# A change to a kernel

A Trainium2 kernel in raw Bass. Each change is traced through the code before it is run; then its result is given, and at the end why.

## The inputs

From the reference program:

~~~python
kernel_name = 'mk_vit_tower_d1_tok_img768_r4_a7be16'
~~~

The reference program's inputs, by name, type and shape:

~~~text
x: float32 [64, 3, 224, 224]
L0_tok_ln1_g: float32 [768]
L0_tok_ln1_b: float32 [768]
L0_tok_W: float32 [768, 192]
L0_tok_b: float32 [192]
L0_tok_ln2_g: float32 [192]
L0_tok_ln2_b: float32 [192]
L0_attn_w_qkv: float32 [576, 192]
L0_attn_b_qkv: float32 [576]
L0_attn_w_proj: float32 [192, 192]
L0_attn_b_proj: float32 [192]
L0_ffn_ln1_g: float32 [192]
L0_ffn_ln1_b: float32 [192]
L0_ffn_in_w: float32 [576, 192]
L0_ffn_in_b: float32 [576]
L0_ffn_out_w: float32 [192, 192]
L0_ffn_out_b: float32 [192]
L0_ffn_mlp_w1: float32 [192, 768]
L0_ffn_mlp_b1: float32 [768]
L0_ffn_mlp_w2: float32 [768, 192]
L0_ffn_mlp_b2: float32 [192]
L0_ffn_ln2_g: float32 [192]
L0_ffn_ln2_b: float32 [192]
L0_ffn_gate_w: float32 [4, 192]
L0_ffn_gate_b: float32 [4]
L0_ffn_exp_w1: float32 [4, 192, 768]
L0_ffn_exp_b1: float32 [4, 768]
L0_ffn_exp_w2: float32 [4, 768, 192]
L0_ffn_exp_b2: float32 [4, 192]
~~~

## The kernel

This version passes the check below. Parts that the changes do not touch are left out, as marked.

~~~python
import itertools
from contextlib import ExitStack
import concourse.bass as bass
from concourse import mybir
ALU = mybir.AluOpType
ACT = mybir.ActivationFunctionType
AX = mybir.AxisListType
F32 = mybir.dt.float32
F16 = mybir.dt.float16
EPS = 1e-5
WSCALE = 16.0
RSQRT_OPS = 2
COUNT_NAMES = itertools.count()
def wait(eng, sem, value):
    if not isinstance(value, int) or value > 0:
        eng.wait_ge(sem, value)
# ... lines 17 to 23 left out
        for sem, value in counts:
# ... lines 25 to 29 left out
        for sem, value in known:
            wait(eng, sem, value)
def attention_phase(nc, block, layers, patch_args, heads=12):
    n_tok, dim = layers[0][0].shape
    name = "a"
    NL = len(layers)
# ... lines 36 to 39 left out
    NU = NL * UL
# ... lines 41 to 43 left out
    tail = dim - 128
# ... lines 45 to 60 left out
        return nc.dram_tensor(f"{name}_{label}", shape, dt, kind="Internal").ap()
    qk_scr = scratch("qk", (2, 2, 3, dim, unit_t), F16)
    inv_scr = scratch("recip", (SUMS, half_t), F32)
    with ExitStack() as ctx:
        def sb(label, shape, dt):
            return ctx.enter_context(nc.sbuf_tensor(f"{name}_{label}", shape, dt))
        def ps(label, shape, dt=F32):
            return ctx.enter_context(nc.psum_tensor(f"{name}_{label}", shape, dt))
        def sem(label):
            return ctx.enter_context(nc.semaphore(f"{name}_{label}"))
# ... lines 71 to 76 left out
        ident = sb("ident", [128, 128], F32)
        lo_mask = sb("lo_mask", [128, 1], F32)
# ... lines 79 to 84 left out
        wf = sb("wf", [128, 2, 3 * dim], F32)
        wh = [sb(f"wh{i}", [128, 2, 3 * dim], F16) for i in range(NL)]
        wl = [sb(f"wl{i}", [128, 2, 3 * dim], F16) for i in range(NL)]
# ... lines 88 to 96 left out
        gcol = sb("gcol", [128, 2], F32)
        bcol = sb("bcol", [128, 2], F32)
# ... lines 99 to 101 left out
        mv = sb("mv", [half_t, 4, 2], F32)
# ... lines 103 to 118 left out
        w_in = [sem(f"w_in{i}") for i in range(NL)]
# ... lines 120 to 131 left out
        xn_s = sem("xn_s")
# ... lines 133 to 173 left out
        USES = {
# ... lines 175 to 178 left out
        def last_reader(use, step):
            order = [u for u in USES if BANK[u] == BANK[use]]
            for back in range(1, 4 * len(order)):
                at = order.index(use) - back
                _, kind, s, per_unit, this = USES[order[at % len(order)]]
# ... lines 184 to 394 left out
        def gpsimd_program(pool, patches):
# ... lines 396 to 437 left out
            def scale_tokens(u, b, layer):
                at, var = scale_ops(u, layer), mv[:, :, 1]
                scale, shift = scales[b], shifts[b]
# ... lines 441 to 459 left out
            def norm_tokens(u, b, layer):
                at, n, scale, shift = scale_ops(u, layer), 1 + layer, scales[b], shifts[b]
# ... lines 462 to 495 left out
        def scalar_program(act, patches):
# ... lines 497 to 618 left out
            def high_rows(u, b, m, layer):
                for which in range(2):
                    wait(act, scr_s[which], 64 * (u - 1))
                wait(act, qk_s, QB * u + m + 1)
                act.activation(qkh[b][:, m, :], misc[BANK[f"QK{m}"]][:, 0:unit_t], ACT.Identity,
                               bias=bq16[layer][:, m:m + 1]).then_inc(qh_s, 1)
# ... lines 625 to 647 left out
        def vector_program(dve, patches):
# ... lines 649 to 820 left out
            def low_rows(u, b, m, layer):
                for which in range(2):
                    wait(dve, scr_s[which], 64 * (u - 1))
                wait(dve, qh_s, QB * u + m + 1)
                dve.scalar_tensor_tensor(out=qkl[b][:, m, :], in0=misc[BANK[f"QK{m}"]][:, 0:unit_t],
                                         scalar=bq16[layer][:, m:m + 1], in1=qkh[b][:, m, :],
                                         op0=ALU.add, op1=ALU.subtract).then_inc(ql_s, 1)
# ... lines 828 to 838 left out
        def tensor_program(pe, patches):
# ... lines 840 to 852 left out
            def bias_products():
                pe.wait_ge(w_f[1], W_READY[1])
                for m in range(QB):
                    cs = slice(m * 128, (m + 1) * 128)
# ... lines 857 to 999 left out
            def rows(bank, u, b, m, layer):
                wait(pe, xl_s, 2 * (u + 1))
                cs = slice(m * 128, (m + 1) * 128)
# ... lines 1003 to 1015 left out
            def turn_rows(bank, u, part):
                if part == 0:
                    wait(pe, xn_s, NORM * u + 4)
                else:
                    wait(pe, xn_s, NORM * (u + 1))
                for t in range(4):
                    at = bank[:, t * half_t:(t + 1) * half_t]
                    if part == 0:
                        ins = pe.transpose(at, xn[:, t, 0:128], ident[0:half_t, 0:half_t])
                    else:
                        ins = pe.transpose(at, xn[:, t, 128:256], ident[0:half_t, 0:half_t])
                ins.then_inc(xt_s, 1)
# ... lines 1028 to 1090 left out
        ins = pe.matmul(out, lhs, rhs, start=(i == 0), stop=(i == len(terms) - 1))
    return ins
def tokenize_phase(nc, outer, block, img, dst, ln1_g, ln1_b, w, bias, ln2_g, ln2_b, told,
# ... lines 1094 to 1099 left out
    R = G_IMG * G_ROWS
# ... lines 1101 to 1104 left out
    feats, dim = w.shape
    KT = feats // 128
    line = patch * side
    UPG = cols // 2
    NU = n_groups * UPG
    half = feats // 2
    assert n_img % G_IMG == 0 and KT % 2 == 0
    with ExitStack() as ctx:
        def sb(label, shape, dt):
            return ctx.enter_context(nc.sbuf_tensor(f"t_{label}", shape, dt))
        def ps(label, shape, dt=F32):
            return ctx.enter_context(nc.psum_tensor(f"t_{label}", shape, dt))
        def sem(label):
            return outer.enter_context(nc.semaphore(f"t_{label}"))
        rows = [nc.alloc_sbuf_tensor_at("t_rows0", [R, chans, line], F32, offset=told["rows0"]), sb("rows1", [R, chans, line], F32)]
        ident = sb("ident", [128, 128], F32)
        ones = sb("ones", [128, R], F32)
        wraw = sb("wraw", [128, KT, dim], F32)
        wf = sb("wf", [128, KT, dim], F32)
        wh = sb("wh", [128, KT, dim], F16)
        wl = sb("wl", [128, KT, dim], F16)
        gcol = sb("gcol", [128, KT], F32)
        bcol = sb("bcol", [128, KT], F32)
        g16 = sb("g16", [128, KT], F32)
# ... lines 1129 to 1138 left out
        mv = [sb(f"mv{i}", [R, 4, 2], F32) for i in range(2)]
        rstd = [sb(f"rstd{i}", [R, 4], F32) for i in range(3)]
# ... lines 1141 to 1152 left out
        consts, w_in, col_in, row_in, w_ok, bp_s = sem("consts"), sem("w_in"), sem("col_in"), sem("row_in"), sem("w_ok"), sem("bp_s")
        rows_in = [sem(f"rows_in{i}") for i in range(2)]
        st_s, mv_s, norm_s = sem("st_s"), sem("mv_s"), sem("norm_s")
        xn_s, tr_s, xh_s, xl_s = sem("xn_s"), sem("tr_s"), sem("xh_s"), sem("xl_s")
# ... lines 1157 to 1207 left out
        def _(pool):
# ... lines 1209 to 1224 left out
            def step(s, kinds):
# ... lines 1226 to 1231 left out
                if "A" in kinds or "C" in kinds:
                    at = NORM * (s - FIRST)
                    cs = slice(0 if "A" in kinds else 2, 4 if "C" in kinds else 2)
# ... lines 1235 to 1250 left out
        def _(act):
# ... lines 1252 to 1266 left out
            def step(s, kinds):
                if "B" in kinds:
# ... lines 1269 to 1271 left out
                    for t in range(2):
                        wait(act, norm_s, NORM * (u + 1))
                        wait(act, tr_s, 2 * (u - 1) + t + 1)
                        act.activation(xn[t][:].rearrange("r (a x) -> r a x", x=patch), patches(rows[gb], 2 * v + t), ACT.Identity,
                                       scale=rstd[u % 3][:, t:t + 1], bias=shift[u % 3][:, t:t + 1]).then_inc(xn_s, 1)
# ... lines 1277 to 1282 left out
            def normalise(u, b):
                wait(act, norm_s, NORM * (u - FIRST + 1))
                wait(act, out_s[u % YN], 16 * (u // YN))
                for t in range(2):
                    act.activation(yn[u % YN][:, t, :], yp[b][0:R, t * dim:(t + 1) * dim], ACT.Identity,
                                   scale=rstd[u % 3][:, 2 + t:3 + t], bias=shift[u % 3][:, 2 + t:3 + t]).then_inc(yn_s, 1)
# ... lines 1289 to 1344 left out
        def _(pe):
# ... lines 1346 to 1352 left out
            def step(s, kinds):
# ... lines 1354 to 1362 left out
                if "C" in kinds:
                    u, b = s, s % 2
                    for t in range(2):
# ... lines 1366 to 1368 left out
                        ins = products(pe, yp[b][0:R, t * dim:(t + 1) * dim],
                                       [(x[b][t][:, k, :], m[:, k, :]) for k in range(KT) for x, m in ((xh, wh), (xh, wl), (xl, wh))]
# ... lines 1371 to 1373 left out
def ffn_phase(nc, x3, h1, out, mlp, experts, ln_g, ln_b, gate_w, gate_b):
    n_tok, dim = x3.shape
    hid = mlp[0].shape[1]
    n_exp = experts[0].shape[0]
    NF = n_exp + 1
    P = 128
    T = 2 * P
    NU = n_tok // T
    CH = hid // P
    tail = dim - P
    MLP = n_exp
    LAYERS = [n_exp, 0, 1, 2, 3]
# ... lines 1386 to 1392 stand in the diff
    first_unit = [sum(sizes[:b]) for b in range(len(sizes))]
    NB = len(sizes)
    assert sum(sizes) == NU and n_exp == 4 and n_tok % T == 0 and CH == 6
    assert all(u % RING + n <= RING for u, n in zip(first_unit, sizes))
# ... lines 1397 to 1399 left out
    w1s = [experts[0][e] for e in range(n_exp)] + [mlp[0]]
    w2s = [experts[2][e] for e in range(n_exp)] + [mlp[2]]
# ... lines 1402 to 1408 stand in the diff
        def sem(label):
            return ctx.enter_context(nc.semaphore(f"f_{label}"))
        ident = sb("ident", [P, P], F32)
        lo_mask = sb("lo_mask", [P, 1], F32)
        row_mask = sb("row_mask", [P, 1], F32)
        ones = sb("ones", [P, P], F16)
        before = sb("before", [P, P], F16)
        w1f = [sb(f"w1f{i}", [P, 2, hid], F32) for i in range(2)]
        w2f = [sb(f"w2f{i}", [P, CH, dim], F32) for i in range(2)]
        w1h = sb("w1h", [P, NF, 2, hid], F16)
        w1l = sb("w1l", [P, NF, 2, hid], F16)
        w2h = sb("w2h", [P, NF, CH, dim], F16)
        w2l = sb("w2l", [P, NF, CH, dim], F16)
        b1c = sb("b1c", [P, NF, CH], F32)
        b2f = sb("b2f", [P, NF, dim], F32)
        b2h = sb("b2h", [P, NF, dim], F16)
        b2r = sb("b2r", [P, NF, dim], F16)
# ... lines 1426 to 1430 left out
        gcol = sb("gcol", [P, 2], F32)
        bcol = sb("bcol", [P, 2], F32)
# ... lines 1433 to 1439 stand in the diff
        place = sb("place", [P, T], F32)
        id_col = sb("id_col", [P, 4], F16)
        tile_no = sb("tile_no", [P, NT], F32)
# ... lines 1443 to 1447 left out
        x4 = [sb(f"x4_{i}", [P, 2, dim], F32) for i in range(3)]
        acc = [sb(f"acc{i}", [P, 2, dim], F32) for i in range(3)]
        stats = sb("stats", [P, 2, 6], F32)
# ... lines 1451 to 1457 stand in the diff
        hl = [sb(f"hl{i}", [P, CH, T], F16) for i in range(2)]
        lg = sb("lg", [P, BMAX, n_exp], F32)
# ... lines 1460 to 1470 left out
        idxf = sb("idxf", [P, BMAX, 2], F32)
        free_no = sb("free_no", [P, 4, n_exp], F32)
# ... lines 1473 to 1479 stand in the diff
        pad_at = sb("pad_at", [P, n_exp], I32)
# ... lines 1481 to 1485 left out
        past = sb("past", [P, n_exp, NT], F32)
        expert_f = sb("expert_f", [P, NT], F32)
# ... lines 1488 to 1503 stand in the diff
        small_in = sem("small_in")
        b1_in = sem("b1_in")
        w_sc = sem("w_sc")
        w_hi = sem("w_hi")
        w_lo = sem("w_lo")
# ... lines 1509 to 1525 left out
        xn_s = sem("xn_s")
        tm_s = sem("tm_s")
# ... lines 1528 to 1535 left out
        sc_s = [sem(f"sc_s{i}") for i in range(4)]
# ... lines 1537 to 1541 left out
        mine_s = sem("mine_s")
# ... lines 1543 to 1552 stand in the diff
        ehl_s = sem("ehl_s")
# ... lines 1554 to 1557 left out
        XN, PRE, POST = 3, 11, 6
# ... lines 1559 to 1564 left out
        W_DMAS = 4
        n_small = 2 * NF - 1 + 2 + 2 * 3
        N_CONST = 27
        def prep_step(n):
            return 3 * n
        @block.sync
        def _(sp):
            def load_weights(n):
# ... lines 1573 to 1578 stand in the diff
                sp.dma_start(w2f[n % 2][:], w2s[f].rearrange("(c p) e -> p c e", p=P)).then_inc(w_in[n % 2], 16)
# ... lines 1580 to 1588 left out
            for f in [MLP, *range(n_exp)]:
                sp.dma_start(b1c[:, f, :], b1s[f].rearrange("(c p) -> p c", p=P), allow_slow_non_contiguous=True).then_inc(b1_in if f == MLP else small_in, 16)
            load_unit(1)
            sp.wait_ge(consts, 4)
            for f in range(NF):
                sp.dma_start(b2f[0:2, f, :], b2s[f].partition_broadcast(2)).then_inc(small_in, 16)
            sp.dma_start(graw[:], gate_w).then_inc(small_in, 16)
            sp.dma_start(gb[:], gate_b.partition_broadcast(P)).then_inc(small_in, 16)
            for col, vec in ((gcol, ln_g), (bcol, ln_b)):
                v = vec.rearrange("(p o) -> p o", o=1)
                sp.dma_start(col[:, 0:1], v[0:P]).then_inc(small_in, 16)
                for part in range(2):
                    sp.dma_start(col[part * tail:(part + 1) * tail, 1:2], v[P:dim]).then_inc(small_in, 16)
            load_weights(1)
            sp.wait_ge(consts, N_CONST)
            for k in range(SPARE):
                at = n_exp * CAP + k * T
                sp.dma_start(listed[at:at + T, :].rearrange("(t p) d -> p t d", p=P), zrows[:]).then_inc(zero_s, 16)
            def store(u):
                wait(sp, acc_s, u + 1)
                wait(sp, out_s, 16 * u)
                sp.dma_start(o_rows[:, 2 * u:2 * u + 2, :], acc[u % 3][:]).then_inc(out_s, 16)
            for s in range(NU + 2):
                if s + 2 < NU:
                    load_unit(s + 2)
                for n in range(2, NF):
                    if s == prep_step(n) - 2:
                        load_weights(n)
                if s >= 2:
                    store(s - 2)
            sp.wait_ge(tab_s, PADS_READY)
            for e in range(n_exp):
                at = sp.value_load(pad_at[0:1, e:e + 1], min_val=0, max_val=n_exp * CAP - T)
                sp.dma_start(listed[bass.ds(at, T), :].rearrange("(t p) d -> p t d", p=P), padrows[:, e]).then_inc(pad_s, 16)
            sp.wait_ge(pad_s, 16 * n_exp)
            sp.wait_ge(zero_s, 16 * SPARE)
            for j in range(4):
                sp.wait_ge(sc_s[j], 16 * NU)
# ... lines 1627 to 1635 stand in the diff
        def _(pool):
            pool.memset(ident[:], 0.0).then_inc(consts, 1)
            pool.memset(lo_mask[:], -1.0).then_inc(consts, 1)
            pool.wait_ge(consts, 2)
            pool.affine_select(out=ident[:], in_=ident[:], compare_op=ALU.not_equal, fill=1.0, base=0,
                               pattern=[[-1, P]], channel_multiplier=1).then_inc(consts, 1)
            pool.memset(lo_mask[0:64, :], 0.0).then_inc(first_s, 1)
# ... lines 1643 to 1652 left out
            pool.memset(zrows[:], 0.0).then_inc(consts, 1)
            pool.memset(zero16[:], 0.0).then_inc(consts, 1)
            pool.memset(xr[:], 0.0).then_inc(consts, 1)
            pool.memset(padrows[:], 0.0).then_inc(consts, 1)
# ... lines 1657 to 1666 left out
            pool.iota(zrows[:, :, ID], pattern=[[P, 2]], base=0, channel_multiplier=1, allow_small_or_imprecise_dtypes=True).then_inc(consts, 1)
            pool.iota(choice[:], pattern=[[1, 2], [0, n_exp]], base=0, channel_multiplier=0, allow_small_or_imprecise_dtypes=True).then_inc(consts, 1)
            pool.iota(region[:], pattern=[[CAP, n_exp]], base=0, channel_multiplier=0, allow_small_or_imprecise_dtypes=True).then_inc(consts, 1)
            pool.iota(expert_no[:], pattern=[[1, n_exp]], base=0, channel_multiplier=0, allow_small_or_imprecise_dtypes=True).then_inc(consts, 1)
            pool.iota(place[:], pattern=[[1, T]], base=0, channel_multiplier=0, allow_small_or_imprecise_dtypes=True).then_inc(consts, 1)
            pool.iota(tile_no[:], pattern=[[1, NT]], base=0, channel_multiplier=0, allow_small_or_imprecise_dtypes=True).then_inc(consts, 1)
            pool.iota(unit_ends[:], pattern=[[T, NU]], base=0, channel_multiplier=0, allow_small_or_imprecise_dtypes=True).then_inc(consts, 1)
            def scatter(u, tiles):
                b = batch_of[u]
                wait(pool, idx_s, b + 1)
                for t in tiles:
                    for c in range(2):
                        j = 2 * t + c
                        wait(pool, sc_s[j], 16 * u)
                        pool.indirect_dma_start(listed, bass.IndirectOffsetOnAxis(ap=idx[b % 4][:, 2 * (u - first_unit[b]) + t, c:c + 1], axis=0),
                                                xr[:, 2 * (u % RING) + t, :], None).then_inc(sc_s[j], 16)
            done = 0
            for s in range(NU + 6):
                due = done < NU and first_unit[batch_of[done]] + sizes[batch_of[done]] - 1 <= s - 6
                if due:
                    scatter(done, (0,))
                if 2 <= s < NU + 2:
                    u = s - 2
                    wait(pool, mv_s, 2 * (u + 1))
                    wait(pool, xn_s, XN * u)
                    rsqrt(pool, rsqrt_s, u * RSQRT_OPS, mv[:, :, 1], rstd[:], eps[:], minus_half[:])
# ... lines 1693 to 1702 left out
            for i in range(NT):
# ... lines 1704 to 1707 left out
                for t in range(2):
                    pool.indirect_dma_start(out, bass.IndirectOffsetOnAxis(ap=idg[i % 3][:, t:t + 1], axis=0), yo[i % 3][:, t, :], None,
                                            compute_op=ALU.add).then_inc(add_s[t], 16)
        @block.scalar
        def _(act):
# ... lines 1713 to 1725 stand in the diff
                wait(act, p1_s, 3 * (u - 1))
                act.copy(mh[u % 2][:].rearrange("p a t -> p (a t)"), tx[:, 0:2 * T]).then_inc(mh_s, 1)
            def hidden(u, pair):
# ... lines 1729 to 1733 left out
                for c in (2 * pair, 2 * pair + 1):
# ... lines 1735 to 1740 stand in the diff
                for part in range(2):
                    act.activation(xf[:, part, :], tm[:, part * T:(part + 1) * T], ACT.Identity,
                                   scale=gcol[:, part:part + 1], bias=bcol[:, part:part + 1]).then_inc(xf_s, 1)
# ... lines 1744 to 1746 left out
            for s in range(NU + 6):
                if 1 <= s <= NU:
                    hidden(s - 1, 2)
                for n in range(1, NF):
                    if s == prep_step(n):
                        high_parts(n)
# ... lines 1753 to 1758 stand in the diff
                if s < NU:
# ... lines 1760 to 1762 left out
                if s - 5 in batch_end:
                    b = batch_end[s - 5]
# ... lines 1765 to 1776 stand in the diff
                wait(act, ehl_s, q - 2)
                for c in (2 * pair, 2 * pair + 1):
# ... lines 1779 to 1793 stand in the diff
            def small_parts():
# ... lines 1795 to 1799 left out
                dve.scalar_tensor_tensor(out=b2r[:], in0=b2h[:], scalar=row_mask[:, 0:1], in1=b2f[:],
                                         op0=ALU.mult, op1=ALU.add).then_inc(g_f, 1)
# ... lines 1802 to 1811 stand in the diff
                dve.tensor_tensor(ml[u % 2][:, 0, :], tx[:, 0:T], mh[u % 2][:, 0, :], ALU.subtract).then_inc(ml_s, 1)
                dve.scalar_tensor_tensor(out=ml[u % 2][:, 1, :], in0=mh[u % 2][:, 1, :], scalar=lo_mask[:, 0:1], in1=tx[:, T:2 * T],
                                         op0=ALU.mult, op1=ALU.add).then_inc(ml_s, 1)
            def low_hidden(u, pair):
                if pair == 0:
                    wait(dve, p2_s, 2 * (u - 1))
                wait(dve, hh_s, CH * u + 2 * (pair + 1))
                wait(dve, hf_s, CH * u + 2 * (pair + 1))
                dve.tensor_tensor(hl[u % 2][:, 2 * pair:2 * pair + 2, :], hf[pair][:], hh[u % 2][:, 2 * pair:2 * pair + 2, :],
                                  ALU.subtract).then_inc(hl_s, 1)
            def residual(u):
                wait(dve, p2_s, 2 * (u + 1))
                wait(dve, xn_s, XN * (u - 2))
                wait(dve, x_in[u % 4], 48 * (u // 4 + 1))
                dve.scalar_tensor_tensor(out=x4[u % 3][:], in0=p2[u % 2][:, 0:2 * dim].rearrange("p (t d) -> p t d", t=2),
                                         scalar=1.0 / WSCALE, in1=xin[u % 4][:, :, 0:dim],
                                         op0=ALU.mult, op1=ALU.add).then_inc(x4_s, 1)
                dve.wait_ge(x4_s, u + 1)
                for t in range(2):
                    dve.bn_stats(stats[:, t, :], x4[u % 3][:, t, :]).then_inc(st_s, 1)
                wait(dve, rsqrt_s, RSQRT_OPS * u)
                wait(dve, out_s, 16 * (u - 2))
                dve.tensor_tensor(acc[u % 3][:], x4[u % 3][:], hres[u % 4][:], ALU.add).then_inc(acc_s, 1)
                dve.wait_ge(st_s, 2 * (u + 1))
                dve.memset(spacer[:], 0.0)
# ... lines 1837 to 1855 stand in the diff
                m, at = 2 * sizes[b], PRE * b
# ... lines 1857 to 1864 left out
                dve.tensor_tensor(ge[:, 0:m], ge[:, 0:m], below[:].unsqueeze(1).to_broadcast(four), ALU.mult).then_inc(route, 1)
                dve.tensor_tensor(gt[:, 0:m], gt[:, 0:m], above[:].unsqueeze(1).to_broadcast(four), ALU.mult).then_inc(route, 1)
# ... lines 1867 to 1877 left out
                dve.scalar_tensor_tensor(out=clg[:, 0:m], in0=rank[:, 0:m], scalar=2.0, in1=lg[:, 0:m], op0=ALU.is_lt, op1=ALU.mult).then_inc(route, 1)
# ... lines 1879 to 1881 left out
                dve.scalar_tensor_tensor(out=dlg[:, 0:m], in0=csum[:, 0:m].to_broadcast([P, m, n_exp]), scalar=-0.5, in1=lg[:, 0:m],
                                         op0=ALU.mult, op1=ALU.add).then_inc(route, 1)
# ... lines 1884 to 1913 left out
            def free_marks(k):
                e, t = k // 4, k % 4
                wait(dve, freed_s, k - 3)
                dve.tensor_scalar(free_oh[k % 4][:], place[:], free_no[:, t, e:e + 1], None, ALU.is_equal).then_inc(mark_s, 1)
# ... lines 1918 to 1923 left out
            for s in range(NU + 7):
# ... lines 1925 to 1930 left out
                for n in range(1, NF):
                    if s == prep_step(n):
# ... lines 1933 to 1939 left out
                if s < NU:
# ... lines 1941 to 1946 stand in the diff
                        free_numbers()
# ... lines 1948 to 1956 left out
            steps = [P, n_exp, NT]
            dve.wait_ge(idx_s, NB)
            dve.tensor_tensor(count[:], last, region[:], ALU.subtract).then_inc(tab_s, 1)
            dve.tensor_copy(pad_at[:], last).then_inc(tab_s, 1)
            dve.wait_ge(free_s, 4)
            dve.tensor_tensor(padid[:], free_id[:], ids[:, 0:2].unsqueeze(2).to_broadcast([P, 2, n_exp]), ALU.subtract).then_inc(tab_s, 1)
# ... lines 1963 to 1967 left out
            dve.tensor_tensor(padid[:], padid[:], few[:].unsqueeze(1).to_broadcast([P, 2, n_exp]), ALU.mult).then_inc(tab_s, 1)
# ... lines 1969 to 1974 left out
            dve.tensor_scalar(skip[:], tiles[:], -float(T), float(CAP), ALU.mult, ALU.add).then_inc(tab_s, 1)
# ... lines 1976 to 1982 left out
            dve.tensor_reduce(expert_f[:].unsqueeze(2), past[:, 0:SPARE].rearrange("p e i -> p i e"), AX.X, ALU.add).then_inc(tab_s, 1)
            dve.wait_ge(tab_s, 15)
            dve.tensor_tensor(past[:], past[:], skip[:].unsqueeze(2).to_broadcast(steps), ALU.mult).then_inc(tab_s, 1)
# ... lines 1986 to 1989 left out
            dve.scalar_tensor_tensor(out=row_f[:], in0=tile_no[:], scalar=float(T), in1=row_f[:], op0=ALU.mult, op1=ALU.add).then_inc(tab_s, 1)
# ... lines 1991 to 2004 stand in the diff
                    wait(dve, e2_s, 2 * (i - 1))
                wait(dve, ehf_s, CH * i + 2 * (pair + 1))
                dve.tensor_copy(hh[i % 2][:, cs, :], hf[pair][:]).then_inc(ehh_s, 1)
                dve.wait_ge(ehh_s, 3 * i + pair + 1)
                dve.tensor_tensor(hl[i % 2][:, cs, :], hf[pair][:], hh[i % 2][:, cs, :], ALU.subtract).then_inc(ehl_s, 1)
            def weigh(i):
                wait(dve, xg_s[i % 3], 16 * (i // 3 + 1))
# ... lines 2012 to 2019 stand in the diff
                wait(dve, e2_s, 2 * (i + 1))
                wait(dve, gate_s, i + 1)
# ... lines 2022 to 2028 stand in the diff
                if i >= 2:
                    weighted(i - 2)
                if 1 <= i <= NT:
# ... lines 2032 to 2039 stand in the diff
        def _(pe):
            pe.wait_ge(consts, 3)
            def small_parts():
                pe.wait_ge(consts, N_CONST)
                pe.wait_ge(small_in, 16 * n_small)
                pe.transpose(pg[:, 0:n_exp], graw[:, 0:P], ident[0:n_exp, 0:n_exp])
                pe.transpose(pg[0:tail, n_exp:2 * n_exp], graw[:, P:dim], ident[0:n_exp, 0:n_exp]).then_inc(g_t, 1)
            def turn_tokens(u):
                wait(pe, x_in[u % 4], 48 * (u // 4 + 1))
                wait(pe, ml_s, 2 * u)
                for part in range(2):
                    for t in range(2):
                        ins = pe.transpose(tx[:, part * T + t * P:part * T + (t + 1) * P], xin[u % 4][:, t, part * P:(part + 1) * P], ident[:])
                ins.then_inc(tx_s, 1)
            def first_product(u, c):
# ... lines 2055 to 2059 left out
                cs, h, l = slice(c * P, (c + 1) * P), mh[u % 2], ml[u % 2]
                ins = products(pe, p1[q % 2][:, (c % 2) * T:(c % 2) * T + T],
                               [(w1h[:, MLP, 0, cs], h[:, 0, :]), (w1l[:, MLP, 0, cs], h[:, 0, :]), (w1h[:, MLP, 0, cs], l[:, 0, :]),
                                (w1h[:, MLP, 1, cs], l[:, 1, :]), (w1l[:, MLP, 1, cs], l[:, 1, :])])
                if c % 2 == 1:
                    ins.then_inc(p1_s, 1)
            def second_product(u, c):
# ... lines 2067 to 2070 left out
                ts = slice(t * P, (t + 1) * P)
                o = p2[u % 2][:, t * dim:(t + 1) * dim]
                for j in (first, first + 1):
                    pe.matmul(o, hh[u % 2][:, j, ts], w2h[:, MLP, j, :], start=(j == 0), stop=False)
                    pe.matmul(o, hh[u % 2][:, j, ts], w2l[:, MLP, j, :], start=False, stop=False)
                    pe.matmul(o, hl[u % 2][:, j, ts], w2h[:, MLP, j, :], start=False, stop=False)
                if u == 0 and c == 2:
# ... lines 2078 to 2094 stand in the diff
                ins.then_inc(pg_s, 1)
            def prefix(b):
# ... lines 2097 to 2118 left out
            pe.wait_ge(w_lo, 2)
            for s in range(NU + 6):
                if s == 1:
                    small_parts()
                for c in range(CH):
# ... lines 2124 to 2126 left out
                        second_product(s - 1, c)
                    if c == 1 and 3 <= s < NU + 3:
                        turn_normed(s - 3)
                    if c == 1 and s + 1 < NU:
                        turn_tokens(s + 1)
                    if c == 2 and s - 5 in batch_end:
                        prefix(batch_end[s - 5])
                    if c == 3 and FREE < s <= FREE + 4:
# ... lines 2135 to 2159 stand in the diff
                t, first = c // 3, 2 * (c % 3)
                if c == 0:
                    wait(pe, y_s, 2 * (i - 1))
                wait(pe, ehl_s, 3 * i + c % 3 + 1)
                ts = slice(t * P, (t + 1) * P)
                o = p2[i % 2][:, t * dim:(t + 1) * dim]
                for j in (first, first + 1):
                    high = w2h[:, bass.ds(e, 1), j, :].rearrange("p a d -> p (a d)")
                    low = w2l[:, bass.ds(e, 1), j, :].rearrange("p a d -> p (a d)")
# ... lines 2169 to 2171 left out
                if c % 3 == 2:
                    bias = b2r[:, bass.ds(e, 1), :].rearrange("p a d -> p (a d)")
# ... lines 2174 to 2180 stand in the diff
                    e = pe.value_load(expert_i[0:1, i:i + 1], min_val=0, max_val=n_exp - 1)
                for c in range(CH):
                    if i < NT:
# ... lines 2184 to 2191 stand in the diff
    def scratch(label):
        return nc.dram_tensor(label, (n_tok, dim), F32, kind="Internal").ap()
# ... lines 2194 to 2222 left out
~~~

## The check

Each version is built for the chip and then run in the instruction-level simulator with its race detector on. The run must end, and the outputs must be finite and agree with the reference within bounds. A version can fail by a data race, a semaphore race, a deadlock, NaN or inf, wrong values, a read of memory that it has not written, or a refusal by the build. The simulator fills memory that was never written with NaN and refuses most reads of bytes that still belong to an earlier tile. The race detector takes semaphore waits and drains, with what follows from them, as order. Queue order serves between TensorE's matmuls and transposes, except in the row-tile case below; on another engine it does not order a compute instruction's write after an earlier compute instruction's read, whatever the distance. It also counts as data races, when nothing orders them, two engines on one PSUM bank and 32-partition quadrant, reads included; two matmuls from different row tiles of one tiling mode into one bank and quadrant; and two Pool instructions in which different Q7 cores both read or both write the same 16 partitions, the cores being counted from each operand's start partition. A wait on an engine's compute instruction covers its earlier compute instructions. Most reads of SBUF or PSUM bytes last written under another tensor's name are refused, padding included.

## Change 1, to the kernel above

~~~diff
--- before.py
+++ after.py
@@ -1386,7 +1386,10 @@
     CAP = n_tok + T
     SPARE = n_exp - 1
     NT = 2 * NU + SPARE
-    DUP, COMB, ID, RW = dim, dim + tail, dim + tail + n_exp, dim + tail + n_exp + 4
+    HIGH, LOW_TAIL, LOW, META = dim, dim + tail, dim + tail + P, 400
+    WORDS = META // 2
+    COMB, ID = LOW // 2, LOW // 2 + n_exp
+    assert dim - P == tail == 64 and LOW == 3 * P and ID < WORDS
     sizes = [5] * 8 + [2, 2, 2, 1, 1, 1]
     RING = 10
     BMAX = 2 * max(sizes)
@@ -1402,7 +1405,8 @@
     b1s = [b1_e[e] for e in range(n_exp)] + [mlp[1]]
     b2s = [b2_e[e] for e in range(n_exp)] + [mlp[3]]
     I32, U32 = mybir.dt.int32, mybir.dt.uint32
-    listed = nc.dram_tensor("f_listed", (n_exp * CAP + SPARE * T, RW), F32, kind="Internal").ap()
+    listed = nc.dram_tensor("f_listed", (n_exp * CAP + SPARE * T, WORDS), F32, kind="Internal").ap()
+    listed16 = listed.bitcast(F16)
     with ExitStack() as ctx:
         def sb(label, shape, dt):
             return ctx.enter_context(nc.sbuf_tensor(f"f_{label}", shape, dt))
@@ -1433,7 +1437,7 @@
         eps = sb("eps", [P, 2], F32)
         minus_half = sb("minus_half", [P, 2], F32)
         ids = sb("ids", [P, 2 * NU], F32)
-        zrows = sb("zrows", [P, 2, RW], F32)
+        zrows = sb("zrows", [P, 2, WORDS], F32)
         choice = sb("choice", [P, 2, n_exp], F32)
         region = sb("region", [P, n_exp], F32)
         expert_no = sb("expert_no", [P, n_exp], F32)
@@ -1451,7 +1455,10 @@
         mv = sb("mv", [P, 2, 2], F32)
         rstd = sb("rstd", [P, 2], F32)
         spacer = sb("spacer", [P, 1], F32)
-        xr = sb("xr", [P, 2 * RING, RW], F32)
+        xr = sb("xr", [P, 2 * RING, WORDS], F32)
+        xr16 = xr.bitcast(F16)
+        xnf = [sb(f"xnf{i}", [P, 2, 256], F32) for i in range(3)]
+        g16 = sb("g16", [P, 2], F32)
         xf = sb("xf", [P, 2, T], F32)
         hf = [sb(f"hf{i}", [P, 2, T], F32) for i in range(3)]
         hh = [sb(f"hh{i}", [P, CH, T], F16) for i in range(2)]
@@ -1473,7 +1480,7 @@
         free_oh = [sb(f"free_oh{i}", [P, T], F16) for i in range(4)]
         zero16 = sb("zero16", [P, 2 * n_exp], F16)
         free_id = sb("free_id", [P, 2, n_exp], F32)
-        padrows = sb("padrows", [P, n_exp, 2, RW], F32)
+        padrows = sb("padrows", [P, n_exp, 2, WORDS], F32)
         count = sb("count", [P, n_exp], F32)
         few = sb("few", [P, n_exp], F32)
         padid = sb("padid", [P, 2, n_exp], F32)
@@ -1488,16 +1495,14 @@
         expert_i = sb("expert_i", [P, NT], I32)
         row_f = sb("row_f", [P, NT], F32)
         row_i = sb("row_i", [P, NT], I32)
-        xg = [sb(f"xg{i}", [P, 2, RW], F32) for i in range(3)]
+        xg = [sb(f"xg{i}", [P, 2, WORDS - LOW // 2], F32) for i in range(3)]
+        xe = [sb(f"xe{i}", [P, 3, T], F16) for i in range(3)]
         mine = sb("mine", [P, 2, n_exp], F32)
         gate = [sb(f"gate{i}", [P, 2, 1], F32) for i in range(3)]
         idg = [sb(f"idg{i}", [P, 2], U32) for i in range(3)]
-        eh = [sb(f"eh{i}", [P, 2, T], F16) for i in range(2)]
-        el = [sb(f"el{i}", [P, 2, T], F16) for i in range(2)]
         yo = [sb(f"yo{i}", [P, 2, dim], F32) for i in range(3)]
         bank = [ctx.enter_context(nc.psum_tensor(f"f_bank{i}", [P, 512], F32)) for i in range(8)]
         p1, p2, tx, tm, pg, pos = bank[0:2], bank[2:4], bank[4], bank[5], bank[6], bank[7]
-        tg = bank[4:6]
         consts = sem("consts")
         first_s = sem("first_s")
         w_in = [sem(f"w_in{i}") for i in range(2)]
@@ -1543,10 +1548,11 @@
         pad_s = sem("pad_s")
         zero_s = sem("zero_s")
         xg_s = [sem(f"xg_s{i}") for i in range(3)]
-        tg_s = sem("tg_s")
-        ef_s = sem("ef_s")
-        eh_s = sem("eh_s")
-        el_s = sem("el_s")
+        xe_s = [sem(f"xe_s{i}") for i in range(3)]
+        split_s = sem("split_s")
+        g16_s = sem("g16_s")
+        fold_s = sem("fold_s")
+        bias_s = sem("bias_s")
         e1_s = sem("e1_s")
         ehf_s = sem("ehf_s")
         ehh_s = sem("ehh_s")
@@ -1573,6 +1579,7 @@
                 f = LAYERS[n]
                 if n >= 2:
                     sp.wait_ge(w_lo, 2 * (n - 1))
+                    wait(sp, fold_s, n - 2)
                 sp.dma_start(w1f[n % 2][:, 0, :], w1s[f][0:P]).then_inc(w_in[n % 2], 16)
                 for part in range(2):
                     sp.dma_start(w1f[n % 2][part * tail:(part + 1) * tail, 1, :], w1s[f][P:dim]).then_inc(w_in[n % 2], 16)
@@ -1627,9 +1634,10 @@
             sp.wait_ge(tab_s, TABLES)
             for i in range(NT):
                 at = sp.value_load(row_i[0:1, i:i + 1], min_val=0, max_val=n_exp * CAP + (SPARE - 1) * T)
-                wait(sp, tg_s, i - 2)
+                wait(sp, e1_s, 3 * (i - 2))
+                sp.dma_start_transpose(xe[i % 3][:], listed16[bass.ds(at, T), 0:LOW]).then_inc(xe_s[i % 3], 16)
                 wait(sp, gate_s, i - 2)
-                sp.dma_start(xg[i % 3][:], listed[bass.ds(at, T), :].rearrange("(t p) d -> p t d", p=P)).then_inc(xg_s[i % 3], 16)
+                sp.dma_start(xg[i % 3][:], listed[bass.ds(at, T), LOW // 2:WORDS].rearrange("(t p) d -> p t d", p=P)).then_inc(xg_s[i % 3], 16)
             sp.wait_ge(add_s[0], 16 * NT)
             sp.wait_ge(add_s[1], 16 * NT)
         @block.gpsimd
@@ -1713,13 +1721,19 @@
             def small_parts():
                 act.wait_ge(small_in, 16 * n_small)
                 act.mul(b2f[:], b2f[:], WSCALE).then_inc(w_sc, 1)
+                act.mul(g16[:], gcol[:], WSCALE).then_inc(g16_s, 1)
                 act.wait_ge(g_t, 1)
                 act.copy(gf[:, 0, :], pg[:, 0:n_exp]).then_inc(g_f, 1)
                 act.copy(gf[0:tail, 1, :], pg[0:tail, n_exp:2 * n_exp]).then_inc(g_f, 1)
             def high_parts(n):
                 f = LAYERS[n]
                 act.wait_ge(w_in[n % 2], 16 * W_DMAS * (n // 2 + 1))
-                act.mul(w1h[:, f], w1f[n % 2][:], WSCALE).then_inc(w_hi, 1)
+                if n == 0:
+                    act.mul(w1h[:, f], w1f[n % 2][:], WSCALE).then_inc(w_hi, 1)
+                else:
+                    act.wait_ge(g16_s, 1)
+                    act.mul(w1h[:, f, 0], w1f[n % 2][:, 0, :], g16[:, 0:1])
+                    act.mul(w1h[:, f, 1], w1f[n % 2][:, 1, :], g16[:, 1:2]).then_inc(w_hi, 1)
                 act.mul(w2h[:, f], w2f[n % 2][:], WSCALE).then_inc(w_hi, 1)
             def high_tokens(u):
                 wait(act, tx_s, u + 1)
@@ -1735,6 +1749,12 @@
                     src = p1[q % 2][:, (c % 2) * T:(c % 2) * T + T]
                     act.activation(hh[u % 2][:, c, :], src, ACT.Gelu, bias=b1c[:, MLP, c:c + 1], scale=1.0 / WSCALE).then_inc(hh_s, 1)
                     act.activation(hf[pair][:, c % 2, :], src, ACT.Gelu, bias=b1c[:, MLP, c:c + 1], scale=1.0 / WSCALE).then_inc(hf_s, 1)
+            def high_rows(u):
+                at = 2 * (u % RING)
+                wait(act, xn_s, XN * u + 2)
+                for j in range(4):
+                    wait(act, sc_s[j], 16 * (u - RING + 1))
+                act.copy(xr16[:, at:at + 2, 0:dim], xnf[u % 3][:, :, 0:dim]).then_inc(split_s, 1)
             def affine_tokens(u):
                 wait(act, tm_s, u + 1)
                 wait(act, pg_s, u)
@@ -1753,6 +1773,7 @@
                 if s < NU:
                     hidden(s, 0)
                 if 3 <= s < NU + 3:
+                    high_rows(s - 3)
                     affine_tokens(s - 3)
                 if s + 1 < NU:
                     high_tokens(s + 1)
@@ -1765,12 +1786,6 @@
                     m = 2 * sizes[b]
                     wait(act, route, PRE * (b + 1))
                     act.activation(th[:, 0:m], dlg[:, 0:m], ACT.Tanh).then_inc(th_s, 1)
-            def affine_rows(i):
-                wait(act, tg_s, i + 1)
-                wait(act, el_s, 2 * i)
-                for part in range(2):
-                    act.activation(xf[:, part, :], tg[i % 2][:, part * T:(part + 1) * T], ACT.Identity,
-                                   scale=gcol[:, part:part + 1], bias=bcol[:, part:part + 1]).then_inc(ef_s, 1)
             def expert_hidden(i, pair, e):
                 q = 3 * i + pair
                 wait(act, e1_s, q + 1)
@@ -1779,15 +1794,13 @@
                     act.activation(hf[pair][:, c % 2, :], p1[q % 2][:, (c % 2) * T:(c % 2) * T + T], ACT.Gelu,
                                    bias=b1c[:, bass.ds(e, 1), c], scale=1.0 / WSCALE).then_inc(ehf_s, 1)
             act.wait_ge(tab_s, TABLES)
-            affine_rows(0)
+            act.wait_ge(bias_s, n_exp)
             for i in range(NT + 1):
                 if i >= 1:
                     expert_hidden(i - 1, 2, e)
                 if i < NT:
                     e = act.value_load(expert_i[0:1, i:i + 1], min_val=0, max_val=n_exp - 1)
                     expert_hidden(i, 0, e)
-                    if i + 1 < NT:
-                        affine_rows(i + 1)
                     expert_hidden(i, 1, e)
         @block.vector
         def _(dve):
@@ -1802,10 +1815,24 @@
                 dve.tensor_copy(id_col[:], ids[:, 0:4]).then_inc(g_f, 1)
             def low_parts(n):
                 f = LAYERS[n]
-                for j, (wf, wh, wl) in enumerate(((w1f[n % 2], w1h, w1l), (w2f[n % 2], w2h, w2l))):
-                    dve.wait_ge(w_hi, 2 * n + j + 1)
-                    dve.scalar_tensor_tensor(out=wl[:, f], in0=wf[:], scalar=WSCALE, in1=wh[:, f],
+                dve.wait_ge(w_hi, 2 * n + 1)
+                if n == 0:
+                    dve.scalar_tensor_tensor(out=w1l[:, f], in0=w1f[0][:], scalar=WSCALE, in1=w1h[:, f],
                                              op0=ALU.mult, op1=ALU.subtract).then_inc(w_lo, 1)
+                else:
+                    dve.wait_ge(g16_s, 1)
+                    for part in range(2):
+                        ins = dve.scalar_tensor_tensor(out=w1l[:, f, part], in0=w1f[n % 2][:, part, :], scalar=g16[:, part:part + 1],
+                                                       in1=w1h[:, f, part], op0=ALU.mult, op1=ALU.subtract)
+                    ins.then_inc(w_lo, 1)
+                dve.wait_ge(w_hi, 2 * n + 2)
+                dve.scalar_tensor_tensor(out=w2l[:, f], in0=w2f[n % 2][:], scalar=WSCALE, in1=w2h[:, f],
+                                         op0=ALU.mult, op1=ALU.subtract).then_inc(w_lo, 1)
+            def folded_bias(n):
+                f = LAYERS[n]
+                dve.wait_ge(small_in, 16 * n_small)
+                dve.wait_ge(fold_s, n)
+                dve.tensor_tensor(b1c[:, f, :], b1c[:, f, :], pg[:, 16 + CH * f:16 + CH * f + CH], ALU.add).then_inc(bias_s, 1)
             def low_tokens(u):
                 wait(dve, mh_s, u + 1)
                 wait(dve, p1_s, 3 * (u - 1))
@@ -1837,19 +1864,28 @@
                 for t in range(2):
                     dve.bn_aggr(mv[:, t, :], stats[:, t, :]).then_inc(mv_s, 1)
             def normed(u):
-                at = 2 * (u % RING)
                 wait(dve, rsqrt_s, RSQRT_OPS * (u + 1))
-                for j in range(4):
-                    wait(dve, sc_s[j], 16 * (u - RING + 1))
+                wait(dve, tm_s, u - 2)
+                wait(dve, split_s, 3 * (u - 2))
                 for t in range(2):
-                    dve.tensor_scalar(xr[:, at + t, 0:dim], x4[u % 3][:, t, :], mv[:, t, 0:1], rstd[:, t:t + 1],
+                    dve.tensor_scalar(xnf[u % 3][:, t, 0:dim], x4[u % 3][:, t, :], mv[:, t, 0:1], rstd[:, t:t + 1],
                                       ALU.subtract, ALU.mult).then_inc(xn_s, 1)
                 dve.wait_ge(xn_s, XN * u + 2)
-                dve.tensor_copy(xr[:, at:at + 2, DUP:DUP + tail], xr[:, at:at + 2, P:dim]).then_inc(xn_s, 1)
+                dve.tensor_copy(xnf[u % 3][:, :, dim:256], xnf[u % 3][:, :, P:dim]).then_inc(xn_s, 1)
+            def low_rows(u):
+                at = 2 * (u % RING)
+                wait(dve, split_s, 3 * u + 1)
+                dve.tensor_tensor(xr16[:, at:at + 2, HIGH:LOW_TAIL], xnf[u % 3][:, :, P:dim], xr16[:, at:at + 2, P:dim],
+                                  ALU.subtract).then_inc(split_s, 1)
+                dve.tensor_tensor(xr16[:, at:at + 2, LOW_TAIL:LOW], xnf[u % 3][:, :, 0:P], xr16[:, at:at + 2, 0:P],
+                                  ALU.subtract).then_inc(split_s, 1)
             def logits(u):
                 at = 2 * (u - first_unit[batch_of[u]])
                 wait(dve, pg_s, u + 1)
                 wait(dve, route, PRE * batch_of[u])
+                for n in range(1, NF):
+                    if u == prep_step(n) - 3:
+                        folded_bias(n)
                 dve.tensor_tensor(lg[:, at:at + 2, :], pg[:, 0:2 * n_exp].rearrange("p (t e) -> p t e", t=2),
                                   gb[:].unsqueeze(1).to_broadcast([P, 2, n_exp]), ALU.add).then_inc(lg_s, 1)
             def choose(b):
@@ -1941,6 +1977,8 @@
                     low_hidden(s, 1)
                 if s == 0:
                     small_parts()
+                if 3 <= s < NU + 3:
+                    low_rows(s - 3)
                 if s - 5 in batch_end:
                     place_rows(batch_end[s - 5])
                     if s == FREE:
@@ -1991,14 +2029,6 @@
             dve.wait_ge(tab_s, 19)
             dve.tensor_copy(row_i[:], row_f[:]).then_inc(tab_s, 1)
             dve.wait_ge(tab_s, TABLES)
-            def split_rows(i):
-                wait(dve, ef_s, 2 * (i + 1))
-                wait(dve, e1_s, 3 * (i - 1))
-                dve.tensor_copy(eh[i % 2][:], xf[:]).then_inc(eh_s, 1)
-                dve.wait_ge(eh_s, i + 1)
-                dve.tensor_tensor(el[i % 2][:, 0, :], xf[:, 0, :], eh[i % 2][:, 0, :], ALU.subtract).then_inc(el_s, 1)
-                dve.scalar_tensor_tensor(out=el[i % 2][:, 1, :], in0=eh[i % 2][:, 1, :], scalar=lo_mask[:, 0:1], in1=xf[:, 1, :],
-                                         op0=ALU.mult, op1=ALU.add).then_inc(el_s, 1)
             def split_hidden(i, pair):
                 cs = slice(2 * pair, 2 * pair + 2)
                 if pair == 0:
@@ -2012,8 +2042,8 @@
                 for t in range(2):
                     wait(dve, add_s[t], 16 * (i - 2))
                 dve.scalar_tensor_tensor(out=mine[:], in0=expert_no[:].unsqueeze(1).to_broadcast([P, 2, n_exp]), scalar=expert_f[:, i:i + 1],
-                                         in1=xg[i % 3][:, :, COMB:ID], op0=ALU.is_equal, op1=ALU.mult).then_inc(mine_s, 1)
-                dve.tensor_copy(idg[i % 3][:], xg[i % 3][:, :, ID]).then_inc(mine_s, 1)
+                                         in1=xg[i % 3][:, :, 0:n_exp], op0=ALU.is_equal, op1=ALU.mult).then_inc(mine_s, 1)
+                dve.tensor_copy(idg[i % 3][:], xg[i % 3][:, :, n_exp]).then_inc(mine_s, 1)
                 dve.wait_ge(mine_s, 2 * (i + 1))
                 dve.tensor_reduce(gate[i % 3][:], mine[:], AX.X, ALU.add).then_inc(gate_s, 1)
             def weighted(i):
@@ -2022,7 +2052,6 @@
                 for t in range(2):
                     dve.tensor_scalar(yo[i % 3][:, t, :], p2[i % 2][:, t * dim:(t + 1) * dim], gate[i % 3][:, t, 0:1], None,
                                       ALU.mult).then_inc(y_s, 1)
-            split_rows(0)
             for i in range(NT + 2):
                 if i < NT:
                     weigh(i)
@@ -2032,8 +2061,6 @@
                     split_hidden(i - 1, 2)
                 if i < NT:
                     split_hidden(i, 0)
-                if i + 1 < NT:
-                    split_rows(i + 1)
                 if i < NT:
                     split_hidden(i, 1)
         @block.tensor
@@ -2078,17 +2105,28 @@
                     pe.wait_ge(g_f, 4)
                 if c % 3 == 2:
                     pe.matmul(o, ones[:], b2r[:, MLP, :], start=False, stop=True).then_inc(p2_s, 1)
+            def fold(n):
+                f, at = LAYERS[n], 16 + CH * LAYERS[n]
+                pe.wait_ge(w_in[n % 2], 16 * W_DMAS * (n // 2 + 1))
+                pe.wait_ge(small_in, 16 * n_small)
+                for c in range(CH):
+                    cs = slice(c * P, (c + 1) * P)
+                    pe.matmul(pg[:, at + c:at + c + 1], w1f[n % 2][:, 0, cs], bcol[:, 0:1], start=True, stop=False)
+                    ins = pe.matmul(pg[:, at + c:at + c + 1], w1f[n % 2][0:tail, 1, cs], bcol[0:tail, 1:2], start=False, stop=True)
+                ins.then_inc(fold_s, 1)
             def turn_normed(u):
-                at = 2 * (u % RING)
                 wait(pe, xn_s, XN * (u + 1))
                 wait(pe, xf_s, 2 * u)
                 for part in range(2):
                     for t in range(2):
-                        ins = pe.transpose(tm[:, part * T + t * P:part * T + (t + 1) * P], xr[:, at + t, part * P:(part + 1) * P], ident[:])
+                        ins = pe.transpose(tm[:, part * T + t * P:part * T + (t + 1) * P], xnf[u % 3][:, t, part * P:(part + 1) * P], ident[:])
                 ins.then_inc(tm_s, 1)
             def gate_logits(u):
                 wait(pe, xf_s, 2 * (u + 1))
                 wait(pe, lg_s, u)
+                for n in range(1, NF):
+                    if u == prep_step(n) - 3:
+                        fold(n)
                 for t in range(2):
                     ins = products(pe, pg[:, t * n_exp:(t + 1) * n_exp],
                                    [(xf[:, part, t * P:(t + 1) * P], gf[:, part, :]) for part in range(2)])
@@ -2135,25 +2173,18 @@
                         free_products(s - FREE - 1)
                     if c == 5 and 3 <= s < NU + 3:
                         gate_logits(s - 3)
-            def turn_rows(i):
-                wait(pe, xg_s[i % 3], 16 * (i // 3 + 1))
-                wait(pe, ef_s, 2 * (i - 1))
-                for part in range(2):
-                    for t in range(2):
-                        ins = pe.transpose(tg[i % 2][:, part * T + t * P:part * T + (t + 1) * P], xg[i % 3][:, t, part * P:(part + 1) * P], ident[:])
-                ins.then_inc(tg_s, 1)
             def expert_first(i, c, e):
                 q = 3 * i + c // 2
                 if c == 0:
-                    wait(pe, el_s, 2 * (i + 1))
+                    wait(pe, xe_s[i % 3], 16 * (i // 3 + 1))
                 if c % 2 == 0:
                     wait(pe, ehf_s, 2 * q - 2)
-                cs, h, l = slice(c * P, (c + 1) * P), eh[i % 2], el[i % 2]
+                cs, x = slice(c * P, (c + 1) * P), xe[i % 3]
                 def weights(w, part):
                     return w[:, bass.ds(e, 1), part, cs].rearrange("p a c -> p (a c)")
                 ins = products(pe, p1[q % 2][:, (c % 2) * T:(c % 2) * T + T],
-                               [(weights(w1h, 0), h[:, 0, :]), (weights(w1l, 0), h[:, 0, :]), (weights(w1h, 0), l[:, 0, :]),
-                                (weights(w1h, 1), l[:, 1, :]), (weights(w1l, 1), l[:, 1, :])])
+                               [(weights(w1h, 0), x[:, 0, :]), (weights(w1l, 0), x[:, 0, :]), (weights(w1h, 0), x[:, 2, :]),
+                                (weights(w1h, 1), x[:, 1, :]), (weights(w1l, 1), x[:, 1, :])])
                 if c % 2 == 1:
                     ins.then_inc(e1_s, 1)
             def expert_second(i, c, e):
@@ -2174,7 +2205,6 @@
                     pe.matmul(o, ones[:], bias, start=False, stop=True).then_inc(e2_s, 1)
             pe.wait_ge(w_lo, 2 * NF)
             pe.wait_ge(tab_s, TABLES)
-            turn_rows(0)
             e = last = None
             for i in range(NT + 1):
                 if i < NT:
@@ -2184,8 +2214,6 @@
                         expert_first(i, c, e)
                     if i >= 1:
                         expert_second(i - 1, c, last)
-                    if c == 2 and i + 1 < NT:
-                        turn_rows(i + 1)
                 last = e
 def vit_tower(nc, a, out):
     n_tok, dim = out.shape[0] * out.shape[1], out.shape[2]
~~~

### Trace

**1. Inventory, in diff order.**
- Constants: HIGH=192, LOW_TAIL=256, LOW=384, META=400, WORDS=200, COMB=192, ID=196 (dim=192, tail=64, P=128, T=256). RW and DUP go.
- `listed`, `zrows`, `xr`, `padrows` rows shrink to 200 words. `listed16` and `xr16` are F16 views.
- New `xnf` x3, `g16`, `xe` x3; `xg` becomes [P,2,8]; `eh`, `el`, `tg` go.
- Semaphores: `xe_s`, `split_s`, `g16_s`, `fold_s`, `bias_s` replace `tg_s`, `ef_s`, `eh_s`, `el_s`.
- SP: extra `fold_s` wait in `load_weights`; a transposing DMA per tile.
- ACT: `g16`, scaled `high_parts`, `high_rows`; `affine_rows` goes.
- DVE: `low_parts` rewritten; `folded_bias`, `low_rows`; `normed` writes `xnf`; `split_rows` goes.
- PE: `fold`, `turn_normed` from `xnf`, `expert_first` from `xe`; `turn_rows` goes.

**2. Row layout.** Halves 0:192 hold the high part, 192:256 the low tail, 256:384 the low part of 0:128. Words 192:196 hold COMB, word 196 ID; 384/2=192, so the fields do not overlap. Words 197:199 of `xr` come from `pool.memset(xr[:], 0.0)`. The transpose of [256,384] fills xe[p,k,:] with column 128k+p: block 0 high, block 1 high tail over low tail, block 2 low. The products pair h0, h0 with w1h/w1l part 0, x2 with w1h part 0, and block 1 with part 1, whose weight rows are the tail twice. The algebra matches the old five terms.

**3. Is the transposing DMA legal?** It is issued from SP, the dtype is 2-byte, the destination is SBUF, 256 is a multiple of 16, and the pitch of 800 bytes is 25 x 32. The Trainium skill's DMA page warns of two transposing streams in flight; here every transpose printed comes from SP, one stream. Whether the builder takes a [128,3,256] destination and a register row offset is not printed.

**4. xe and xg reuse.** For i=3, SP waits e1_s >= 3, meaning all three increments of tile 0, so PE has read xe[0]. For i=100 it waits 294 = 3*97+3, tile 97. The last tile follows the same formula. PE waits xe_s[i%3] >= 16*(i//3+1), one DMA per slot in flight. xg waits gate_s >= i-2; `weigh` waits mine_s before the reduce, covering both xg reads. `mine` reads words 0:4 and `idg` word 4, which are 192:196 and 196 of the row.

**5. Removed waits.** el_s used to hold PE before p1 writes. Now q=0 and q=1 wait nothing on ehf_s. The last MLP reads of p1 are ACT's `hidden(NU-1,...)`; DVE's `low_hidden` waits hh_s and hf_s, and PE waits `tab_s` TABLES, later on DVE. That orders them. For q=2, `ehf_s >= 2` covers both reads of q=0. hf reuse on ACT starts behind tab_s as well.

**6. Scaled weights.** ACT n=1: the first mul has no increment, the second raises w_hi; a wait on it covers the earlier one. DVE waits 2n+1, then 2n+2, and w_lo still rises by 2. g16 is written in `small_parts` behind small_in, and both readers wait g16_s. It multiplies WSCALE in, and `scale=1.0 / WSCALE` undoes it. The place where ACT calls `small_parts` is left out, but PE already waits g_f >= 4 at u=0.

**7. Fold.** `fold(n)` runs when u=3n-3: u=0,3,6,9, at PE step 3n. Columns 16+6f, f=0..3, span 16..39, away from 0:8. The matmuls give w1[:,cs].T @ b over rows 0:128 and 0:64 of the tail, so the duplicate half is not added twice. start=True clears the bank's bits, but each two-matmul group closes before the next begins. Both sit at row start 0. The unscaled w1f suits b1c, since bias is added after 1/WSCALE. The affine bias for padding rows disappears, but their gates are zero.

**8. Does pg collide between PE and DVE?** PE enters after `wait(pe, lg_s, u)`. DVE reads columns 16.. after pg_s >= u+1, and the lg_s increment follows `folded_bias`, so the next PE write is held. ACT's graw copies precede g_f=4. ACT reads expert b1c only after bias_s >= 4; `hidden` touches only the MLP row.

**9. Weight reloads.** n=2: w_lo >= 2, fold wait 0. n=3: fold_s >= 1 guards w1f[1]. n=4: fold_s >= 2 guards w1f[0]. SP issues n=4 at its step 10, needing DVE and PE step 6; PE needs it at step 12. No cycle.

**10. xr writes.** `high_rows(u)` waits xn_s >= 3u+2 and sc_s >= 16(u-9). For u=10 that is scatter(0), issued at Pool step 10, against ACT step 13. For u=48, scatter(38) is at Pool step 46, ACT step 51. Before the first unit, does the Pool memset of xr order with ACT? xn_s comes from DVE after rsqrt_s, a Pool increment after the memset. `low_rows` precedes `place_rows` on DVE, and idx_s lets Pool scatter only afterwards. DVE's COMB writes are left out, but follow `low_rows` of their units through the route.

**11. split_s has two incrementers.** Per unit: one from ACT, two from DVE. `low_rows(u)` waits 3u+1. Could ACT's copy u+1 stand in for a DVE increment of unit u-1? That copy waits xn_s from `normed(u+1)`, which follows `low_rows(u-1)` on DVE if it sits at step u+3 (Pool's rsqrt of u at step u+2 suggests this), so no. `normed(u)` waits 3(u-2). DVE has issued at most 2(u-2), so ACT has done at least u-2 copies, which covers unit u-3. DVE's own reads of unit u-3 lie a round trip back, behind hl_s, PE's products and p2_s in `residual(u)`. The data is ordered. The exact place of `normed` in the DVE loop is left out, so a strict semaphore detector remains a modest risk.

**12. xnf.** PE reads all 256 columns: 0:192 and the copy 192:256, behind xn_s >= 3(u+1). Overwriting waits tm_s >= u-2, which is unit u-3. F16 pairs read as F32 in the scatter are finite, since a finite half stays below 0x7C00.

**13. Space.** Savings per partition: xr 5120, padrows 2048, zrows 512, xg 6144, eh/el 4096. Additions: xnf 6144, xe 4608, g16 8. The total falls.

**14. Weighing.** No certain fault follows from the printed lines. Ranked risks: split_s with mixed incrementers (semaphore race), then the build's view of the dynamic transpose. The riskiest new access is DVE's rewrite of xnf, closed by `wait(dve, tm_s, u - 2)` and `wait(dve, split_s, 3 * (u - 2))`. The forecast is a pass.

Verdict before the run: it passes the check (chance of passing: 70 in 100).

### Result

The version passed the check. It also gave the right result on a Trainium2 chip.

## Why change 1 passed

A near version failed with a data race:

~~~text
PsumBankConflict: PSUM bank conflict (core 0): DVE READ(f_bank6) and the earlier PE WRITE(f_bank6) both use PSUM bank 6, partitions 0-31, and nothing orders them: the earlier instruction is PE instruction #17226 and engine DVE is only synchronized with PE instructions through #17193.
Prior Instruction I-38257 :  PE Matmult out=[dt.float32@f_bank6_set+4:[[512, 128], [1, 4]]] in=[dt.float32@f_gf_set+4:[[8, 128], [1, 4]], dt.float32@f_xf_set+384:[[512, 128], [1, 128]]] start_tensor_calc=False stop_tensor_calc=True tile_size=(128, 128) tile_position=(0, 0)  update:S[f_pg_s]++1
[cut]
~~~

From that version to this one (the hunks that bear on the fault; 5 others are left out):

~~~diff
--- before.py
+++ after.py
@@ -1883,4 +1884,7 @@
                 wait(dve, pg_s, u + 1)
                 wait(dve, route, PRE * batch_of[u])
+                for n in range(1, NF):
+                    if u == prep_step(n) - 3:
+                        folded_bias(n)
                 dve.tensor_tensor(lg[:, at:at + 2, :], pg[:, 0:2 * n_exp].rearrange("p (t e) -> p t e", t=2),
                                   gb[:].unsqueeze(1).to_broadcast([P, 2, n_exp]), ALU.add).then_inc(lg_s, 1)
@@ -1976,7 +1980,4 @@
                 if 3 <= s < NU + 3:
                     low_rows(s - 3)
-                for n in range(1, NF):
-                    if s == prep_step(n) + 1:
-                        folded_bias(n)
                 if s - 5 in batch_end:
                     place_rows(batch_end[s - 5])
@@ -2124,4 +2125,7 @@
                 wait(pe, xf_s, 2 * (u + 1))
                 wait(pe, lg_s, u)
+                for n in range(1, NF):
+                    if u == prep_step(n) - 3:
+                        fold(n)
                 for t in range(2):
                     ins = products(pe, pg[:, t * n_exp:(t + 1) * n_exp],
@@ -2164,7 +2168,4 @@
                     if c == 1 and s + 1 < NU:
                         turn_tokens(s + 1)
-                    for n in range(1, NF):
-                        if c == 4 and s == prep_step(n):
-                            fold(n)
                     if c == 2 and s - 5 in batch_end:
                         prefix(batch_end[s - 5])
~~~

The easiest break was bank 6 (`pg`), which now holds both the gate logits and the folded bias sums. The deciding rule is stated by the message and the PSUM skill page: two engines on one bank and quadrant need an order, reads and disjoint columns included.

In this version PE runs `fold(n)` only after `wait(pe, lg_s, u)`. DVE runs `folded_bias(n)` after `wait(dve, pg_s, u + 1)` and before the instruction that raises `lg_s`. The `pg_s` wait covers the fold and logit writes, and the next PE write to `pg` needs `lg_s` at u+1, so it follows the bias read.

The near version ran `fold(n)` at `c == 4`, ahead of `gate_logits` and its `lg_s` wait, and `folded_bias(n)` in a separate place at `s == prep_step(n) + 1`. There it waited on `fold_s`, which covers the fold but not the next unit's gate matmul, and no `lg_s` increment held PE back for it. The message names that matmul (update `f_pg_s`, #17226) with DVE synchronized only through #17193. The printed part of it does not name the DVE instruction; `folded_bias` is likely, since `logits` waits on `pg_s`.

This version passed in the simulator and gave the right result on the chip. The near version on a chip: not run; the PSUM page describes such an overlap as a real hardware error.

The trace in hindsight. The forecast was right. Step 8 decided it: "the lg_s increment follows `folded_bias`, so the next PE write is held". Step 7 has one false clause, "The affine bias for padding rows disappears". `folded_bias` adds the w1-by-`bcol` sum to `b1c`, which every row receives, so a zero row still gets it. Step 11's "at most 2(u-2)" rests on the left-out place of `normed`, and it contradicts the place that step 11 itself assumes: with `normed(u)` at step u+2, `low_rows(u-2)` at step u+1 has already run, so DVE has issued at least 2(u-1). Having passed `low_rows(u-3)`, which waits 3(u-3)+1, is enough to cover ACT's copy of unit u-3. Step 10's COMB writes were also left out. The result settles the doubts on mixed `split_s` increments and on the build taking the transpose with a register offset.

To carry over. When an added computation borrows columns of a PSUM bank already handed between PE and DVE, check that its write and its read both fall inside the existing two-way handshake, or inside a two-way handshake of their own that also orders them with the other engine's other accesses to that bank. A semaphore for the added write alone does not cover later PE writes to that bank.
